# Issuing the binary layer's expert-weight matmuls one slot earlier in the tensor engine's staggered strip pipeline

A Trainium2 kernel in raw Bass, reviewed for correctness before it was run.

## The reference

~~~python
import numpy as np
import jax
import jax.numpy as jnp
def _softmax(x, axis=-1):
    return jax.nn.softmax(x, axis=axis)
def _gelu(x):
    return jax.nn.gelu(x, approximate=True)
def _silu(x):
    return jax.nn.silu(x)
def _sigmoid(x):
    return jax.nn.sigmoid(x)
def _layernorm(x, axis=-1, eps=1e-05):
    m = jnp.mean(x, axis=axis, keepdims=True)
    v = jnp.var(x, axis=axis, keepdims=True)
    return (x - m) / jnp.sqrt(v + eps)
def _scatter_add(tgt, idx, src, axis=0):
    return tgt.at[idx].add(src)
def _segment_sum(src, seg, n):
    return jax.ops.segment_sum(src, seg, n)
kernel_name = 'mk_vit_tower_d2_tok_img256_r4_cf2a62'
def setup_inputs(seed: int=0):
    np.random.seed(seed)
    _w = jnp.asarray
    def _rec_inputs():
        import jax
        import jax.numpy as jnp
        _rk = jax.random.key(seed)
        x = -0.000125008 + 0.999885 * jax.random.normal(jax.random.fold_in(_rk, 1), (4, 64, 64, 64), jnp.float32)
        return x
    x = _rec_inputs()
    def _L0_tok_setup():
        import jax, jax.numpy as jnp
        import numpy as np
        DIM = 64
        NH = 8
        WH, WW = (8, 8)
        def _rope_axis(x, axis):
            half = x.shape[-1]
            inv_freq = 1.0 / 10000.0 ** (jnp.arange(0, half, 2, dtype=jnp.float32) / half)
            pos = jnp.arange(x.shape[axis], dtype=jnp.float32)
            ang = pos[:, None] * inv_freq
            cos, sin = (jnp.cos(ang), jnp.sin(ang))
            shape = [1, 1, 1, ang.shape[-1]]
            shape[axis] = ang.shape[0]
            cos = cos.reshape(shape).astype(x.dtype)
            sin = sin.reshape(shape).astype(x.dtype)
            x1, x2 = (x[..., 0::2], x[..., 1::2])
            r1 = x1 * cos - x2 * sin
            r2 = x1 * sin + x2 * cos
            return jnp.stack([r1, r2], axis=-1).reshape(x.shape)
        def _rope2(x):
            half = x.shape[-1] // 2
            return jnp.concatenate([_rope_axis(x[..., :half], 1), _rope_axis(x[..., half:], 2)], axis=-1)
        key = jax.random.key(seed)
        ks = jax.random.split(key, 5)
        B, H, W, C = (32, 64, 64, DIM)
        s = 1.0 / np.sqrt(C)
        return {'x': jax.random.normal(ks[0], (B, H, W, C), dtype=jnp.float32), 'qkv_w': jax.random.uniform(ks[1], (3 * C, C), jnp.float32, -s, s), 'qkv_b': jax.random.uniform(ks[2], (3 * C,), jnp.float32, -s, s), 'proj_w': jax.random.uniform(ks[3], (C, C), jnp.float32, -s, s), 'proj_b': jax.random.uniform(ks[4], (C,), jnp.float32, -s, s)}
    _L0_tok_all = _L0_tok_setup()
    _L0_tok_in = {k: v for k, v in _L0_tok_all.items() if k in ('qkv_w', 'qkv_b', 'proj_w', 'proj_b')}
    del _L0_tok_all
    def _L0_attn_setup():
        import jax, jax.numpy as jnp
        import numpy as np
        import math
        B, N, DIM = (2, 1024, 64)
        NUM_HEADS = 8
        HEAD_DIM = DIM // NUM_HEADS
        WINDOW = 7
        def local_mask(seq_len: int, window_size: int=WINDOW) -> jnp.ndarray:
            grid = int(math.isqrt(seq_len))
            idx = jnp.arange(seq_len)
            row, col = (idx // grid, idx % grid)
            half = window_size // 2
            ok_row = jnp.abs(row[:, None] - row[None, :]) <= half
            ok_col = jnp.abs(col[:, None] - col[None, :]) <= half
            return ok_row & ok_col
        key = jax.random.key(seed)
        k1, k2, k3, k4 = jax.random.split(key, 4)
        x = jax.random.normal(k1, (B, N, DIM), dtype=jnp.float32)
        W_qkv = jax.random.normal(k2, (3 * DIM, DIM), dtype=jnp.float32) * DIM ** (-0.5)
        W_proj = jax.random.normal(k3, (DIM, DIM), dtype=jnp.float32) * DIM ** (-0.5)
        b_proj = jax.random.normal(k4, (DIM,), dtype=jnp.float32) * 0.01
        temperature = jnp.ones((1,), dtype=jnp.float32)
        return {'x': x, 'W_qkv': W_qkv, 'W_proj': W_proj, 'b_proj': b_proj, 'temperature': temperature}
    _L0_attn_all = _L0_attn_setup()
    _L0_attn_in = {k: v for k, v in _L0_attn_all.items() if k in ('W_qkv', 'W_proj', 'b_proj', 'temperature')}
    del _L0_attn_all
    def _L0_ffn_setup():
        import jax, jax.numpy as jnp
        import numpy as np
        B, T, IN_DIM = (64, 64, 64)
        HID, OUT_DIM = (128, 64)
        N_LAYERS, N_EXPERTS, N_SHARED = (2, 16, 1)
        key = jax.random.key(seed)
        ks = jax.random.split(key, 10)
        s = 0.02
        x = jax.random.normal(ks[0], (B, T, IN_DIM), dtype=jnp.float32)
        route_id = jax.random.randint(ks[1], (B,), 0, N_EXPERTS)
        Wi = jax.random.normal(ks[2], (HID, IN_DIM), dtype=jnp.float32) * s
        bi = jnp.zeros((HID,), dtype=jnp.float32)
        Wr = jax.random.normal(ks[3], (N_LAYERS, N_EXPERTS, HID, HID), dtype=jnp.float32) * s
        br = jax.random.normal(ks[4], (N_LAYERS, N_EXPERTS, HID), dtype=jnp.float32) * s
        Ws = jax.random.normal(ks[5], (N_LAYERS, N_SHARED, HID, HID), dtype=jnp.float32) * s
        bs = jax.random.normal(ks[6], (N_LAYERS, N_SHARED, HID), dtype=jnp.float32) * s
        Wo = jax.random.normal(ks[7], (OUT_DIM, HID), dtype=jnp.float32) * s
        bo = jnp.zeros((OUT_DIM,), dtype=jnp.float32)
        return {'x': x, 'route_id': route_id, 'Wi': Wi, 'bi': bi, 'Wr': Wr, 'br': br, 'Ws': Ws, 'bs': bs, 'Wo': Wo, 'bo': bo}
    _L0_ffn_all = _L0_ffn_setup()
    _L0_ffn_in = {k: v for k, v in _L0_ffn_all.items() if k in ('route_id', 'Wi', 'bi', 'Wr', 'br', 'Ws', 'bs', 'Wo', 'bo')}
    del _L0_ffn_all
    def _L1_attn_setup():
        import jax, jax.numpy as jnp
        import numpy as np
        EMBED_DIM = 64
        SEQ_LEN = 1024
        BATCH = 8
        ALPHA = 0.99
        key = jax.random.key(seed)
        k_x, k_w, k_b = jax.random.split(key, 3)
        x = jax.random.normal(k_x, (BATCH, SEQ_LEN, EMBED_DIM), dtype=jnp.float32)
        Wqkv = jax.random.normal(k_w, (EMBED_DIM, 3 * EMBED_DIM), dtype=jnp.float32) * EMBED_DIM ** (-0.5)
        bqkv = jax.random.normal(k_b, (3 * EMBED_DIM,), dtype=jnp.float32) * 0.02
        return {'x': x, 'Wqkv': Wqkv, 'bqkv': bqkv}
    _L1_attn_all = _L1_attn_setup()
    _L1_attn_in = {k: v for k, v in _L1_attn_all.items() if k in ('Wqkv', 'bqkv')}
    del _L1_attn_all
    def _L1_ffn_setup():
        import jax, jax.numpy as jnp
        import numpy as np
        B, H, E, IN, OUT = (1024, 1, 8, 64, 64)
        @jax.custom_vjp
        def bin_active(x):
            return jnp.sign(x)
        def _ba_fwd(x):
            return (jnp.sign(x), x)
        def _ba_bwd(x, g):
            return (g * (jnp.abs(x) <= 1.0).astype(g.dtype),)
        bin_active.defvjp(_ba_fwd, _ba_bwd)
        @jax.custom_vjp
        def bin_gate(x):
            return (x > 0.5).astype(x.dtype)
        def _bg_fwd(x):
            return ((x > 0.5).astype(x.dtype), None)
        def _bg_bwd(_, g):
            return (g,)
        bin_gate.defvjp(_bg_fwd, _bg_bwd)
        key = jax.random.key(seed)
        k1, k2, k3, k4, k5 = jax.random.split(key, 5)
        x = jax.random.normal(k1, (B, H, IN), dtype=jnp.float32)
        weight = jax.random.normal(k2, (H, E, IN, OUT), dtype=jnp.float32) * 0.05
        proj_w = jax.random.normal(k3, (E, IN), dtype=jnp.float32) * 0.05
        proj_b = jax.random.normal(k4, (E,), dtype=jnp.float32) * 0.05
        scale = jax.random.normal(k5, (H, 1, OUT), dtype=jnp.float32) * 0.1
        return {'x': x, 'weight': weight, 'proj_w': proj_w, 'proj_b': proj_b, 'scale': scale}
    _L1_ffn_all = _L1_ffn_setup()
    _L1_ffn_in = {k: v for k, v in _L1_ffn_all.items() if k in ('weight', 'proj_w', 'proj_b', 'scale')}
    del _L1_ffn_all
    return {'x': x, 'L0_tok_qkv_w': _L0_tok_in['qkv_w'], 'L0_tok_qkv_b': _L0_tok_in['qkv_b'], 'L0_tok_proj_w': _L0_tok_in['proj_w'], 'L0_tok_proj_b': _L0_tok_in['proj_b'], 'L0_attn_W_qkv': _L0_attn_in['W_qkv'], 'L0_attn_W_proj': _L0_attn_in['W_proj'], 'L0_attn_b_proj': _L0_attn_in['b_proj'], 'L0_attn_temperature': _L0_attn_in['temperature'], 'L0_ffn_route_id': _L0_ffn_in['route_id'], 'L0_ffn_Wi': _L0_ffn_in['Wi'], 'L0_ffn_bi': _L0_ffn_in['bi'], 'L0_ffn_Wr': _L0_ffn_in['Wr'], 'L0_ffn_br': _L0_ffn_in['br'], 'L0_ffn_Ws': _L0_ffn_in['Ws'], 'L0_ffn_bs': _L0_ffn_in['bs'], 'L0_ffn_Wo': _L0_ffn_in['Wo'], 'L0_ffn_bo': _L0_ffn_in['bo'], 'L1_attn_Wqkv': _L1_attn_in['Wqkv'], 'L1_attn_bqkv': _L1_attn_in['bqkv'], 'L1_ffn_weight': _L1_ffn_in['weight'], 'L1_ffn_proj_w': _L1_ffn_in['proj_w'], 'L1_ffn_proj_b': _L1_ffn_in['proj_b'], 'L1_ffn_scale': _L1_ffn_in['scale']}
def reference(x, L0_tok_qkv_w, L0_tok_qkv_b, L0_tok_proj_w, L0_tok_proj_b, L0_attn_W_qkv, L0_attn_W_proj, L0_attn_b_proj, L0_attn_temperature, L0_ffn_route_id, L0_ffn_Wi, L0_ffn_bi, L0_ffn_Wr, L0_ffn_br, L0_ffn_Ws, L0_ffn_bs, L0_ffn_Wo, L0_ffn_bo, L1_attn_Wqkv, L1_attn_bqkv, L1_ffn_weight, L1_ffn_proj_w, L1_ffn_proj_b, L1_ffn_scale):
    import jax
    import jax.numpy as jnp
    def _L0_tok_ref(x, qkv_w, qkv_b, proj_w, proj_b):
        import jax, jax.numpy as jnp
        import numpy as np
        DIM = 64
        NH = 8
        WH, WW = (8, 8)
        def _rope_axis(x, axis):
            half = x.shape[-1]
            inv_freq = 1.0 / 10000.0 ** (jnp.arange(0, half, 2, dtype=jnp.float32) / half)
            pos = jnp.arange(x.shape[axis], dtype=jnp.float32)
            ang = pos[:, None] * inv_freq
            cos, sin = (jnp.cos(ang), jnp.sin(ang))
            shape = [1, 1, 1, ang.shape[-1]]
            shape[axis] = ang.shape[0]
            cos = cos.reshape(shape).astype(x.dtype)
            sin = sin.reshape(shape).astype(x.dtype)
            x1, x2 = (x[..., 0::2], x[..., 1::2])
            r1 = x1 * cos - x2 * sin
            r2 = x1 * sin + x2 * cos
            return jnp.stack([r1, r2], axis=-1).reshape(x.shape)
        def _rope2(x):
            half = x.shape[-1] // 2
            return jnp.concatenate([_rope_axis(x[..., :half], 1), _rope_axis(x[..., half:], 2)], axis=-1)
        B, H, W, C = x.shape
        hd = C // NH
        N = WH * WW
        xw = x.reshape(B, H // WH, WH, W // WW, WW, C).transpose(0, 1, 3, 2, 4, 5).reshape(-1, N, C)
        qkv = xw @ qkv_w.T + qkv_b
        qkv = qkv.reshape(-1, N, 3, NH, hd).transpose(2, 0, 3, 1, 4)
        q, k, v = (qkv[0], qkv[1], qkv[2])
        q = _rope2(q.reshape(-1, WH, WW, hd)).reshape(-1, NH, N, hd)
        k = _rope2(k.reshape(-1, WH, WW, hd)).reshape(-1, NH, N, hd)
        scale = hd ** (-0.5)
        attn = jax.nn.softmax(q * scale @ jnp.swapaxes(k, -2, -1), axis=-1)
        out = (attn @ v).transpose(0, 2, 1, 3).reshape(-1, N, C)
        out = out.reshape(B, H // WH, W // WW, WH, WW, C).transpose(0, 1, 3, 2, 4, 5).reshape(B, H * W, C)
        return out @ proj_w.T + proj_b
    def _L0_attn_ref(x, W_qkv, W_proj, b_proj, temperature):
        import jax, jax.numpy as jnp
        import numpy as np
        import math
        B, N, DIM = (2, 1024, 64)
        NUM_HEADS = 8
        HEAD_DIM = DIM // NUM_HEADS
        WINDOW = 7
        def local_mask(seq_len: int, window_size: int=WINDOW) -> jnp.ndarray:
            grid = int(math.isqrt(seq_len))
            idx = jnp.arange(seq_len)
            row, col = (idx // grid, idx % grid)
            half = window_size // 2
            ok_row = jnp.abs(row[:, None] - row[None, :]) <= half
            ok_col = jnp.abs(col[:, None] - col[None, :]) <= half
            return ok_row & ok_col
        Bb, Nn, C = x.shape
        scale = HEAD_DIM ** (-0.5)
        qkv = (x @ W_qkv.T).reshape(Bb, Nn, 3, NUM_HEADS, HEAD_DIM)
        qkv = jnp.transpose(qkv, (2, 0, 3, 1, 4))
        q, k, v = (qkv[0], qkv[1], qkv[2])
        attn = jnp.einsum('bhqd,bhkd->bhqk', q, k) * (scale * temperature[0])
        mask = local_mask(Nn)
        attn = jnp.where(mask[None, None, :, :], attn, -jnp.inf)
        attn = jax.nn.softmax(attn, axis=-1)
        out = jnp.einsum('bhqk,bhkd->bhqd', attn, v)
        out = jnp.transpose(out, (0, 2, 1, 3)).reshape(Bb, Nn, C)
        return out @ W_proj.T + b_proj
    def _L0_ffn_ref(x, route_id, Wi, bi, Wr, br, Ws, bs, Wo, bo):
        import jax, jax.numpy as jnp
        import numpy as np
        B, T, IN_DIM = (64, 64, 64)
        HID, OUT_DIM = (128, 64)
        N_LAYERS, N_EXPERTS, N_SHARED = (2, 16, 1)
        flat = x.reshape(-1, x.shape[-1])
        n_tok = flat.shape[0]
        route = jnp.repeat(route_id, n_tok // route_id.shape[0])
        h = jax.nn.relu(flat @ Wi.T + bi)
        n_layers, n_experts = (Wr.shape[0], Wr.shape[1])
        for l in range(n_layers):
            shared = (jnp.einsum('nd,shd->snh', h, Ws[l]) + bs[l][:, None, :]).mean(axis=0)
            routed = jnp.zeros_like(h)
            for e in range(n_experts):
                ye = h @ Wr[l, e].T + br[l, e]
                routed = routed + jnp.where((route == e)[:, None], ye, 0.0)
            h = jax.nn.relu(shared + routed + h)
        out = h @ Wo.T + bo
        return out.reshape(*x.shape[:-1], out.shape[-1])
    def _L1_attn_ref(x, Wqkv, bqkv):
        import jax, jax.numpy as jnp
        import numpy as np
        EMBED_DIM = 64
        SEQ_LEN = 1024
        BATCH = 8
        ALPHA = 0.99
        bs, sl, d = x.shape
        qkv = x @ Wqkv + bqkv
        q, k, v = jnp.split(qkv, 3, axis=-1)
        i = jnp.arange(sl, dtype=jnp.float32)
        M = jnp.where(i[:, None] >= i[None, :], jnp.power(jnp.float32(ALPHA), i[:, None] - i[None, :]), 0.0)
        scores = jnp.einsum('bqd,bkd->bqk', q, k) / jnp.sqrt(jnp.float32(d))
        out = jnp.einsum('bqk,bkd->bqd', scores * M, v)
        return out
    def _L1_ffn_ref(x, weight, proj_w, proj_b, scale):
        import jax, jax.numpy as jnp
        import numpy as np
        B, H, E, IN, OUT = (1024, 1, 8, 64, 64)
        @jax.custom_vjp
        def bin_active(x):
            return jnp.sign(x)
        def _ba_fwd(x):
            return (jnp.sign(x), x)
        def _ba_bwd(x, g):
            return (g * (jnp.abs(x) <= 1.0).astype(g.dtype),)
        bin_active.defvjp(_ba_fwd, _ba_bwd)
        @jax.custom_vjp
        def bin_gate(x):
            return (x > 0.5).astype(x.dtype)
        def _bg_fwd(x):
            return ((x > 0.5).astype(x.dtype), None)
        def _bg_bwd(_, g):
            return (g,)
        bin_gate.defvjp(_bg_fwd, _bg_bwd)
        xh = jnp.transpose(x, (1, 0, 2))
        gate = jax.nn.sigmoid(jnp.einsum('hbi,ei->hbe', xh, proj_w) + proj_b)
        gate = bin_gate(gate)
        w = jnp.einsum('hbe,heio->hbio', gate, weight)
        xb = bin_active(xh)
        wb = bin_active(w)
        y = jnp.einsum('hbi,hbio->hbo', xb, wb)
        y = y * scale
        return jnp.transpose(y, (1, 0, 2))
    h = _L0_tok_ref(x, L0_tok_qkv_w, L0_tok_qkv_b, L0_tok_proj_w, L0_tok_proj_b)
    h = h + _L0_attn_ref(_layernorm(h, axis=-1), L0_attn_W_qkv, L0_attn_W_proj, L0_attn_b_proj, L0_attn_temperature)
    h = h + _L0_ffn_ref(_layernorm(h, axis=-1), L0_ffn_route_id, L0_ffn_Wi, L0_ffn_bi, L0_ffn_Wr, L0_ffn_br, L0_ffn_Ws, L0_ffn_bs, L0_ffn_Wo, L0_ffn_bo)
    h = h + _L1_attn_ref(_layernorm(h, axis=-1), L1_attn_Wqkv, L1_attn_bqkv)
    h = h + _L1_ffn_ref(_layernorm(h, axis=-1), L1_ffn_weight, L1_ffn_proj_w, L1_ffn_proj_b, L1_ffn_scale)
    return h
_drawn_inputs = setup_inputs
def setup_inputs(seed=0):
    import zlib
    import numpy as np
    out = dict(_drawn_inputs(seed))
    spreads = {'L0_ffn_bi': (0.0, 0.301), 'L0_ffn_bo': (0.0, 0.1)}
    factors = {'L0_attn_b_proj': 3.697,
     'L0_ffn_Wr': 6.292,
     'L0_ffn_br': 8.0,
     'L0_ffn_Ws': 5.34,
     'L0_ffn_bs': 8.0,
     'L1_ffn_weight': 8.0,
     'L1_ffn_proj_w': 8.0,
     'L1_ffn_proj_b': 27.645,
     'L1_ffn_scale': 8.0}
    for name, (base, spread) in spreads.items():
        noise = np.random.default_rng([zlib.crc32(name.encode()), seed]).standard_normal(out[name].shape)
        drawn = base * np.exp(spread * noise) if base else spread * noise
        out[name] = jnp.asarray(drawn.astype(out[name].dtype))
    for name, factor in factors.items():
        out[name] = (out[name] * factor).astype(out[name].dtype)
    return out
~~~

## The kernel before

This version passed the check below.

Parts that the change does not touch are left out, as marked.

~~~python
from contextlib import ExitStack
import numpy as np
import concourse.bass as bass
from concourse import mybir
F32 = mybir.dt.float32
BF16 = mybir.dt.bfloat16
I32 = mybir.dt.int32
ALU = mybir.AluOpType
ACT = mybir.ActivationFunctionType
AX = mybir.AxisListType
P = 128
B, H, W, C = 4, 64, 64, 64
NH, HD = 8, 8
TOK = B * H * W
TILES = TOK // P
WIN = 8
QP = 4
NQ = QP * QP
HALF = 3
KS = QP + 2 * HALF
NKL = KS * KS
NKT = WIN * WIN
PW = W + 2 * HALF
CMOD = 12
NAUG = KS + CMOD + 1
BIG = 1.0e9
HID, NEXP, NLAY = 128, 16, 2
KL_ROWS = C + NAUG
NG = 8
EPS = 1e-5
ALPHA = 0.99
STRIPS = H // QP
GP = 4
def shape_tables():
# ... lines 35 to 37 left out
    d = ch % HD
    half = HD // 2
    freq = (1.0 / 10000.0 ** (np.arange(0, half, 2, dtype=np.float32) / half)).astype(np.float32)
    f = freq[(d % half) // 2]
    wpos = np.arange(WIN * W)
    pos = np.where((d < half)[:, None], (wpos // WIN % WIN)[None, :], (wpos % WIN)[None, :])
    ang = (pos.astype(np.float32) * f[:, None]).astype(np.float32)
    cos, sin = np.cos(ang), np.sin(ang) * np.where(d % 2 == 0, -1.0, 1.0)[:, None]
# ... lines 46 to 78 left out
    t["decay_q"] = np.tile((ALPHA ** (i + 1) / np.sqrt(C))[None, :], (C, 2)).astype(np.float32)
# ... lines 80 to 82 left out
def build(nc, a, out):
    ctx = ExitStack()
    with ctx:
        def sb(name, shape, dt=F32):
            return ctx.enter_context(nc.sbuf_tensor(name, shape, dt))
        def sem(name):
            return ctx.enter_context(nc.semaphore(name))
        bank = {n: ctx.enter_context(nc.psum_tensor("ps_" + n, [P, 512], F32)) for n in ("T", "J1", "AV", "OT")}
        double = [ctx.enter_context(nc.psum_tensor("ps_D%d" % n, [P, 1024], F32)) for n in range(2)]
# ... lines 92 to 109 left out
        w_3 = sb("w_3", [P, 3, C * C * NG // P], BF16)
        w_parts = sb("w_parts", [P, C * C], BF16)
        pair_sel = sb("pair_sel", [P, 2], BF16)
        pair_f = sb("pair_f", [P, 2])
# ... lines 114 to 144 left out
        xb2 = sb("xb2", [P, 2, 256], BF16)
        g3 = sb("g3", [P, 2, 256], BF16)
        sgn, prod = sb("sgn", [P, 2, 1024], BF16), sb("prod", [P, 2, 1024], BF16)
        ys, yo = sb("ys", [P, 2, C]), sb("yo", [P, 2, C])
        kx_d = nc.dram_tensor("kx_d", (B, 2, C, PW * PW), F32, kind="Internal").ap()
        qs_d = nc.dram_tensor("qs_d", (C, TOK), F32, kind="Internal").ap()
# ... lines 151 to 173 left out
        L = named("pre", "stats", "mv", "veps", "rstd", "xn", "xT_ps", "xT_sb", "k_ps", "q_ps", "k_sb", "q_sb", "stored", "padded")
        FF = named("ffn", "stats", "mv", "veps", "rstd", "xn", "xT_ps", "xT_sb", "w_in", "hid_ps", "hid_sb", "out_ps", "h_done")
        RT = named("ret", "stats", "mv", "veps", "rstd", "xn", "xT_ps", "xT_sb", "qk_ps", "qk_sb", "kv_ps", "kd", "v", "qd", "s_ps",
                   "sd", "kv_sum", "state", "reset", "out_ps", "h_done")
        BN = named("bin", "stats", "mv", "veps", "rstd", "xn", "xT_ps", "xb", "xT_sb", "g_ps", "gates", "w_ps", "sign", "prod",
# ... lines 179 to 181 left out
        KL = C + NAUG
# ... lines 183 to 188 left out
        NKEY = {NKT: lambda p: p // 4, NKL: lambda p: p}
# ... lines 190 to 195 left out
        TOKC = dict(nv=1, s=T1, nk=NKT, np=32, ng=8, q=tok_q, k=tok_k, kv=P, v=lambda p: vsb[:, p // 4, :], at=tok_at)
        LOCC = dict(nv=2, s=T2, nk=NKL, np=16, ng=4, q=loc_q, k=loc_k, kv=NKL, v=lambda p: vsb[0:NKL, p, :], at=loc_at)
        onehot_v = onehot[:, :].rearrange("k (p n) -> k p n", p=32)
        S = [bank["S0"], bank["S1"]]
# ... lines 200 to 209 left out
        NT = TOK // 512
        NS = TOK // 256
        block = ctx.enter_context(nc.Block())
        @block.sync
        def _(sp):
# ... lines 215 to 271 left out
                    sp.dma_start(kst[C:KL, :], a["kaug"][bass.ds(s, 1), :, :].rearrange("a c n -> (a c) n")).then_inc(T2["k_in"], 16)
                    wait(sp, T2["scores"], i * LOCC["ng"])
                    for n in range(NH):
                        sp.dma_start(q_blocks[n * HD:(n + 1) * HD, 0:16, n, :],
                                     qs_d[n * HD:(n + 1) * HD, bass.ds(i * 256, 256)].rearrange("d (p q) -> d p q", q=NQ)).then_inc(T2["q_in"], 16)
            sp.wait_ge(s_prep, 2)
            sp.wait_ge(s_route, 4)
            sp.wait_ge(s_parts, 5)
            for k in range(3):
                for g in range(NG):
                    r = P // NG
                    sp.dma_start(w_parts[k * NG + g:k * NG + g + 1, :].rearrange("a (r n) -> a r n", r=r), w_3[g * r:(g + 1) * r, k:k + 1, :]).then_inc(s_moved, 16)
            def weights_in(i):
                wait(sp, FF["hid_sb"], i * 3)
                settle(sp)
                e = sp.value_load(route_x[0:1, bass.ds(i, 1)], min_val=0, max_val=NEXP)
                sp.dma_start(w_exp[:, :, :], experts[:, :, bass.ds(e, 1), :].rearrange("p l a n -> p l (a n)")).then_inc(FF["w_in"], 16)
            def store(i):
                wait(sp, BN["y"], i + 1)
                settle(sp)
                sp.dma_start(o_v[:, bass.ds(i * 2, 2), :], yo[:, :, :]).then_inc(BN["stored"], 16)
            def stores(j):
                if not isinstance(j, int) or j < NS:
                    weights_in(j)
                if not isinstance(j, int) or j >= 4:
                    store(j - 4)
            for j in range(4):
                stores(j)
            with sp.Fori(4, NS) as j:
                stores(j)
            for j in range(NS, NS + 4):
                stores(j)
            wait(sp, BN["stored"], 16 * NS)
        @block.gpsimd
        def _(gp):
            fills = [(xT[:, :], 0.0), (aT[:, :], 0.0), (xnT[0][:, :], 0.0), (xnT[1][:, :], 0.0), (xnT[2][:, :], 0.0), (xT[C:C + 1, :], 1.0), (aT[C:C + 1, :], 1.0), (xnT[0][C:C + 1, :], 1.0), (xnT[1][C:C + 1, :], 1.0), (xnT[2][C:C + 1, :], 1.0),
                     (ones_row[:, :], 0.0), (ones_row[0:1, :], 1.0), (minus_half[:, :], -0.5), (zeros[:, :], 0.0), (xpad[:, :], 0.0),
                     (kpad[:, :], 0.0), (vsb[:, :, :], 0.0), (vsb[:, :, C:C + 1], 1.0), (qexp[:, :], 0.0), (onehot[:, :], 0.0),
                     (kpatch[:, :], 0.0), (xpatch[:, :], 0.0), (prob[:, :, :], 0.0), (qk3[:, :], 0.0), (qd3[:, :], 0.0), (state[:, :, :], 0.0),
                     (g3[:, :, :], 0.0), (w_parts[:, :], 0.0), (m_sb[:, :], 0.0), (experts[:, :, NEXP:NEXP + 1, :], 0.0)]
            assert len(fills) == NCONST
            for n, (dst, value) in enumerate(fills):
                if n:
                    gp.wait_ge(s_const, n)
                gp.memset(dst, value).then_inc(s_const, 1)
            gp.wait_ge(s_const, NCONST)
            def patches(buf, n):
                v = buf[0:n, :]
                return bass.AP(v.tensor, v.offset, [list(v.ap[0]), [QP, 16], [PW, KS], [1, KS]])
            def inv_std(name, q, i, after):
                _, _, veps, rstd = ln_sb[name]
                wait(gp, *after)
                wait(gp, q["veps"], i + 1)
                gp.tensor_tensor(rstd[:, :], veps[:, :], minus_half[:, 0:veps.shape[1]], ALU.pow).then_inc(q["rstd"], 1)
            with gp.Fori(0, NT) as i:
                inv_std("pre", L, i, (L["rstd"], i))
            with gp.Fori(0, NS) as i:
                wait(gp, T2["k_in"], (i + 1) * 48)
                wait(gp, T2["k_patch"], i)
                wait(gp, T2["v_ps"], i * 2)
                settle(gp)
                gp.tensor_copy(xpatch[0:C, :].rearrange("c (p r w) -> c p r w", p=16, r=KS), patches(xst, C)).then_inc(T2["x_patch"], 1)
                wait(gp, T2["scores"], i * LOCC["ng"])
                settle(gp)
                wait(gp, T2["x_patch"], i + 1)
                settle(gp)
                gp.tensor_copy(kpatch[0:KL, :].rearrange("c (p r w) -> c p r w", p=16, r=KS), patches(kst, KL)).then_inc(T2["k_patch"], 1)
            def inv_stds(j):
                if not isinstance(j, int) or j < NS:
                    inv_std("ffn", FF, j, (BN["rstd"], j - 2))
                if not isinstance(j, int) or 1 <= j < NS + 1:
                    inv_std("ret", RT, j - 1, (FF["rstd"], j + 1, NS))
                if not isinstance(j, int) or j >= 2:
                    inv_std("bin", BN, j - 2, (RT["rstd"], j, NS))
            for j in range(2):
                inv_stds(j)
            with gp.Fori(2, NS) as j:
                inv_stds(j)
            for j in range(NS, NS + 2):
                inv_stds(j)
        @block.tensor
        def _(pe):
            def attention(c, i):
                q, nk, ng = c["s"], c["nk"], c["ng"]
                for g in range(ng):
                    wait(pe, q["max_done"], i * ng + g)
                    for u in range(GP):
                        mm = pe.matmul(bank["MX"][:, u * nk:(u + 1) * nk], c["q"](g * GP + u, True), c["k"](g * GP + u, True),
                                       start=True, stop=True)
                    mm.then_inc(q["max_scores"], 1)
                wait(pe, q["max_done"], (i + 1) * ng)
                pe.transpose(bank["T"][:, 0:P], m_sb[:, :], ident[:, :]).then_inc(q["maxT"], 1)
                wait(pe, q["negmax"], i + 1)
                def scores(g):
                    wait(pe, q["exp_done"], i * ng + g + 1)
                    settle(pe)
                    for u in range(GP):
                        o = S[g % 2][0:nk, u * P:(u + 1) * P]
                        pe.matmul(o, c["k"](g * GP + u, False), c["q"](g * GP + u, False), start=True, stop=False)
                        mm = pe.matmul(o, onehot_v[:, g * GP + u, 0:nk], mT[:, :], start=False, stop=True)
                    mm.then_inc(q["scores"], 1)
                def values(g):
                    wait(pe, q["exp_done"], i * ng + g + 3)
                    wait(pe, q["norm_done"], (i * ng + g) * 2)
                    for u in range(GP):
                        mm = pe.matmul(bank["AV"][:, u * P:(u + 1) * P], prob[0:c["kv"], g % 2, u * P:(u + 1) * P],
                                       c["v"](g * GP + u), start=True, stop=True)
                    mm.then_inc(q["av_done"], 1)
                def select(g):
                    wait(pe, q["norm_done"], (i * ng + g + 1) * 2)
                    for u in range(GP):
                        p = g * GP + u
                        r, w = c["at"](p)
                        o = bank["OT"][0:C, :].rearrange("c (r w) -> c r w", w=W)[:, r:r + QP, w:w + QP]
                        mm = pe.matmul(o, msk[:, g % 2, u * C:(u + 1) * C], selr[:, g % 2, u * NQ:(u + 1) * NQ], start=True, stop=True)
                    mm.then_inc(q["sel_done"], 1)
                for g in range(ng + 2):
                    if g < ng:
                        scores(g)
                    if 1 <= g <= ng:
                        if g == 1:
                            wait(pe, q["v_sb"], (i + 1) * c["nv"])
                        values(g - 1)
                    if g >= 2:
                        select(g - 2)
            def project(q, i, n, w):
                wait(pe, q["attn_out"], i + 1)
                wait(pe, q["h_done"], i)
                for t in range(n):
                    mm = pe.matmul(bank["J2"][:, t * C:(t + 1) * C], aT[:, t * P:(t + 1) * P], w[:, :], start=True, stop=True)
                mm.then_inc(q["proj"], 1)
            def turn(src, width, n, q, k):
                settle(pe)
                for t in range(n):
                    mm = pe.transpose(bank["T"][0:width, t * P:(t + 1) * P], src(t), ident[:, :])
                mm.then_inc(q[k], 1)
            pe.wait_ge(s_w, 16 * NLOADS)
            pe.wait_ge(s_const, NCONST)
            pe.wait_ge(s_prep, 3)
            with pe.Fori(0, NT) as i:
                wait(pe, T1["x_in"], (i + 1) * 16)
                wait(pe, T1["negmax"], i)
                turn(lambda t: xin[:, t, :], C, 4, T1, "xT_ps")
                wait(pe, T1["xT_sb"], i + 1)
                wait(pe, T1["h_done"], i)
                pe.matmul(bank["J1"][:, :], w_qk[:, :], xT[:, :], start=True, stop=True)
                pe.matmul(bank["J2"][:, :], w_qk_swap[:, :], xT[:, :], start=True, stop=True).then_inc(T1["qk_ps"], 1)
                wait(pe, T1["attn_out"], i)
                for n in range(8):
                    mm = pe.matmul(bank["OT"][0:NKT, n * C:(n + 1) * C], xT[:, n * NKT:(n + 1) * NKT], w_v1[:, :], start=True, stop=True)
                mm.then_inc(T1["v_ps"], 1)
                wait(pe, T1["v_sb"], i + 1)
                wait(pe, T1["q_in"], (i + 1) * 16 * NH)
                wait(pe, T1["rope"], (i + 1) * 3)
                attention(TOKC, i)
                project(T1, i, 4, w_p1)
            with pe.Fori(0, NT) as i:
                wait(pe, L["xn"], (i + 1) * 4)
                turn(lambda t: xn[:, t, :], C, 4, L, "xT_ps")
                wait(pe, L["xT_sb"], i + 2)
                wait(pe, L["k_sb"], i)
                wait(pe, L["q_sb"], i * 2)
                xw = xpad[:, :].rearrange("c (r w) -> c r w", w=PW)[:, :, HALF:HALF + W]
                settle(pe)
                pe.matmul(bank["J1"][0:C, :], w_k2[:, :], xw, start=True, stop=True).then_inc(L["k_ps"], 1)
                pe.matmul(bank["J2"][0:C, :], w_q2[:, :], xw, start=True, stop=True).then_inc(L["q_ps"], 1)
            with pe.Fori(0, NS) as i:
                wait(pe, T2["x_patch"], i + 1)
                wait(pe, T2["k_patch"], i + 1)
                wait(pe, T2["q_in"], (i + 1) * 16 * NH + 16)
                for hf in range(2):
                    if hf == 0:
                        wait(pe, T2["attn_out"], i)
                    else:
                        wait(pe, T2["v_sb"], i * 2 + 1)
                    for u in range(8):
                        p = hf * 8 + u
                        mm = pe.matmul(bank["OT"][0:NKL, u * C:(u + 1) * C], xpatch[:, p * NKL:(p + 1) * NKL], w_v2[:, :], start=True, stop=True)
                    mm.then_inc(T2["v_ps"], 1)
                wait(pe, T2["v_sb"], i * 2 + 2)
                attention(LOCC, i)
                project(T2, i, 2, w_p2)
            pe.wait_ge(s_moved, 16 * 3 * NG + 2)
            def strips(j, par):
                f, r, g, q = (inside(j - k) for k in range(4))
                def weights(k):
                    wait(pe, BN["sign"], (q) * 8 + k + 1)
                    for u in range(4):
                        mm = pe.matmul(double[k % 2][:, u * 256:(u + 1) * 256],
                                       w_parts[:, (k * 4 + u) * P:(k * 4 + u + 1) * P], g3[:, 1 - par, :], start=True, stop=True)
                    mm.then_inc(BN["w_ps"], 1)
                def reduce(k):
                    if k == 0:
                        wait(pe, BN["y_scaled"], q)
                    wait(pe, BN["prod"], q * 8 + k + 1)
                    for u in range(4):
                        for t in range(2):
                            mm = pe.matmul(bank["AV"][:, t * C + (k * 4 + u) * 2:t * C + (k * 4 + u) * 2 + 2],
                                           prod[:, k % 2, u * 256 + t * P:u * 256 + (t + 1) * P], pair_sel[:, :], start=True, stop=True)
                    mm.then_inc(BN["y_part"], 1)
                for k in range(8):
                    if q is not None:
                        if k == 0:
                            wait(pe, BN["gates"], q + 1)
                        weights(k)
                        if k:
                            reduce(k - 1)
                    if k == 0 and f is not None:
                        wait(pe, FF["xn"], (f + 1) * 2)
                        wait(pe, RT["state"], (f - 1) * 2, 2 * NS)
                        turn(lambda t: xn_f[:, t, :], C, 2, FF, "xT_ps")
                    if k == 1:
                        if f is not None:
                            wait(pe, FF["xT_sb"], f + 1)
                            wait(pe, FF["h_done"], f)
                            pe.matmul(bank["J1"][:, 0:256], w_i[:, :], xnT[0][:, :], start=True, stop=True).then_inc(FF["hid_ps"], 1)
                        if r is not None:
                            wait(pe, RT["xn"], (r + 1) * 2)
                            wait(pe, FF["xT_sb"], r + 2, NS)
                            turn(lambda t: xn_r[:, t, :], C, 2, RT, "xT_ps")
                    if k == 2:
                        if f is not None:
                            wait(pe, FF["w_in"], (f + 1) * 16)
                            wait(pe, FF["hid_sb"], f * 3 + 1)
                            pe.matmul(bank["J1"][:, 0:256], w_exp[:, 0, 0:HID], hidT[:, 0, :], start=True, stop=True).then_inc(FF["hid_ps"], 1)
                        if g is not None:
                            wait(pe, BN["xn"], (g + 1) * 2)
                            wait(pe, RT["xT_sb"], g + 2, NS)
                            turn(lambda t: xn2[:, t, :, :], P, 2, BN, "xT_ps")
                        if r is not None:
                            wait(pe, RT["xT_sb"], r + 1)
                            wait(pe, RT["h_done"], r)
                            settle(pe)
                            pe.matmul(bank["OT"][0:C, 0:256], w_q3[:, :], xnT[1][:, :], start=True, stop=True)
                            pe.matmul(bank["OT"][0:C, 256:512], w_k3[:, :], xnT[1][:, :], start=True, stop=True).then_inc(RT["qk_ps"], 1)
                    if k == 3:
                        if g is not None:
                            wait(pe, BN["xT_sb"], g + 1)
                            wait(pe, FF["hid_sb"], g * 3 + 8, 3 * NS)
                            settle(pe)
                            pe.matmul(bank["J1"][0:3 * NG, 0:256], w_gate[:, :], xnT[2][:, :], start=True, stop=True).then_inc(BN["g_ps"], 1)
                        if r is not None:
                            wait(pe, BN["xb"], r)
                            wait(pe, BN["xT_sb"], r)
                            for t in range(2):
                                mm = pe.matmul(bank["T"][:, t * P:(t + 1) * P], xnT[1][:, t * P:(t + 1) * P], w_kv3[:, :], start=True, stop=True)
                            mm.then_inc(RT["kv_ps"], 1)
                        if f is not None:
                            wait(pe, FF["hid_sb"], f * 3 + 2)
                            wait(pe, BN["gates"], f - 1)
                            pe.matmul(bank["J1"][:, 0:256], w_exp[:, 1, 0:HID], hidT[:, 1, :], start=True, stop=True).then_inc(FF["hid_ps"], 1)
                    if k == 4:
                        if r is not None:
                            wait(pe, RT["qk_sb"], r + 1)
                            for t in range(2):
                                mm = pe.matmul(bank["OT"][:, t * P:(t + 1) * P], qk3[:, 256 + t * P:256 + (t + 1) * P], qk3[:, t * P:(t + 1) * P],
                                               start=True, stop=True)
                            mm.then_inc(RT["s_ps"], 1)
                        if f is not None:
                            wait(pe, FF["hid_sb"], f * 3 + 3)
                            for t in range(2):
                                pe.matmul(bank["J1"][:, t * C:(t + 1) * C], hidT[:, 2, t * P:(t + 1) * P], w_o[:, :], start=True, stop=False)
                                mm = pe.matmul(bank["J1"][:, t * C:(t + 1) * C], ones_row[:, :], b_o[:, :], start=False, stop=True)
                            mm.then_inc(FF["out_ps"], 1)
                    if k == 6 and r is not None:
                        wait(pe, RT["kd"], r + 1)
                        wait(pe, RT["v"], r + 1)
                        wait(pe, RT["sd"], r + 1)
                        wait(pe, RT["qd"], r + 1)
                        wait(pe, RT["reset"], r + 1)
                        for t in range(2):
                            if t:
                                wait(pe, RT["state"], r * 2 + 1)
                                settle(pe)
                            pe.matmul(bank["T"][0:C, 0:C], kd3[:, t, :], v3[:, t, :], start=True, stop=True).then_inc(RT["kv_sum"], 1)
                            pe.matmul(bank["OT"][:, t * C:(t + 1) * C], sd3[:, t, :], v3[:, t, :], start=True, stop=False)
                            mm = pe.matmul(bank["OT"][:, t * C:(t + 1) * C], qd3[:, t * P:(t + 1) * P], state[:, t, :], start=False, stop=True)
                        mm.then_inc(RT["out_ps"], 1)
                if q is not None:
                    reduce(7)
            staggered(pe, strips)
        @block.scalar
        def _(act):
            def neg_max(c, i):
                q = c["s"]
                wait(act, q["maxT"], i + 1)
                act.activation(mT[:, :], bank["T"][:, 0:P], ACT.Copy, scale=-1.0).then_inc(q["negmax"], 1)
            def attention(c, i):
                q, nk, ng = c["s"], c["nk"], c["ng"]
                neg_max(c, i)
                for g in range(ng):
                    wait(act, q["scores"], i * ng + g + 1)
                    wait(act, q["av_done"], i * ng + g + 1)
                    act.activation(prob[0:nk, g % 2, :], S[g % 2][0:nk, :], ACT.Exp).then_inc(q["exp_done"], 1)
                wait(act, q["sel_done"], (i + 1) * ng + 2)
                n = c["np"] * NQ
                act.activation(aT[0:C, 0:n], bank["OT"][0:C, 0:n], ACT.Copy).then_inc(q["attn_out"], 1)
            act.wait_ge(s_w, 16 * NLOADS)
            act.wait_ge(s_const, NCONST)
            act.activation(rstd_warm[:, :], ident[:, 0:1], ACT.Exp)
            act.sem_inc(T1["exp_done"], 2)
            act.sem_inc(T2["exp_done"], 2)
            act.sem_inc(BN["sign"], 2)
            act.sem_inc(L["xT_sb"], 1)
            with act.Fori(0, NT) as i:
                wait(act, T1["xT_ps"], i + 1)
                act.activation(xT[0:C, :].rearrange("c (n r w) -> c n r w", n=8, r=WIN),
                               bank["T"][0:C, :].rearrange("c (r n w) -> c n r w", n=8, r=WIN), ACT.Copy).then_inc(T1["xT_sb"], 1)
                wait(act, T1["v_ps"], i + 1)
                act.activation(vsb[0:NKT, 0:8, 0:C], bank["OT"][0:NKT, :].rearrange("p (n c) -> p n c", c=C), ACT.Copy).then_inc(T1["v_sb"], 1)
                attention(TOKC, i)
            with act.Fori(0, NT) as i:
                wait(act, L["xT_ps"], i + 1)
                wait(act, L["stored"], i * 48)
                act.activation(xpad[0:C, :].rearrange("c (r w) -> c r w", w=PW)[:, :, HALF:HALF + W],
                               bank["T"][0:C, :].rearrange("c (r w) -> c r w", w=W), ACT.Copy).then_inc(L["xT_sb"], 1)
                wait(act, L["k_ps"], i + 1)
                act.activation(kpad[:, :].rearrange("c (r w) -> c r w", w=PW)[:, :, HALF:HALF + W],
                               bank["J1"][0:C, :].rearrange("c (r w) -> c r w", w=W), ACT.Copy).then_inc(L["k_sb"], 1)
            with act.Fori(0, NS) as i:
                for hf in range(2):
                    wait(act, T2["v_ps"], i * 2 + hf + 1)
                    act.activation(vsb[0:NKL, hf * 8:hf * 8 + 8, 0:C], bank["OT"][0:NKL, :].rearrange("p (n c) -> p n c", c=C), ACT.Copy).then_inc(T2["v_sb"], 1)
                attention(LOCC, i)
            def strips(j, par):
                f, r, g, q = (inside(j - k) for k in range(4))
                for k in range(8):
                    if q is not None:
                        wait(act, BN["w_ps"], q * 8 + k + 1)
                        wait(act, BN["prod"], q * 8 + k - 1)
                        act.activation(sgn[:, k % 2, :], double[k % 2][:, :], ACT.Sign).then_inc(BN["sign"], 1)
                    if k == 1:
                        if f is not None:
                            wait(act, FF["xT_ps"], f + 1)
                            act.activation(xnT[0][0:C, :], bank["T"][0:C, 0:256], ACT.Copy).then_inc(FF["xT_sb"], 1)
                    if k == 2:
                        if f is not None:
                            wait(act, FF["hid_ps"], f * 3 + 1)
                            wait(act, FF["out_ps"], f)
                            act.activation(hidT[:, 0, :], bank["J1"][:, 0:256], ACT.Relu).then_inc(FF["hid_sb"], 1)
                        if r is not None:
                            wait(act, RT["xT_ps"], r + 1)
                            act.activation(xnT[1][0:C, :], bank["T"][0:C, 0:256], ACT.Copy).then_inc(RT["xT_sb"], 1)
                    if k == 3:
                        if f is not None:
                            wait(act, FF["hid_ps"], f * 3 + 2)
                            act.activation(hidT[:, 1, :], bank["J1"][:, 0:256], ACT.Relu, bias=w_exp[:, 0, HID:HID + 1]).then_inc(FF["hid_sb"], 1)
                        if g is not None:
                            wait(act, BN["xT_ps"], g + 1)
                            wait(act, BN["prod"], (g - 1) * 8)
                            act.activation(xnT[2][0:C, :], bank["T"][0:C, 0:256], ACT.Copy).then_inc(BN["xT_sb"], 1)
                            act.activation(xb2[:, par, :], bank["T"][:, 0:256], ACT.Sign).then_inc(BN["xb"], 1)
                        if r is not None:
                            wait(act, RT["qk_ps"], r + 1)
                            act.activation(qk3[0:C, :], bank["OT"][0:C, :], ACT.Copy).then_inc(RT["qk_sb"], 1)
                    if k == 4:
                        if f is not None:
                            wait(act, FF["hid_ps"], f * 3 + 3)
                            act.activation(hidT[:, 2, :], bank["J1"][:, 0:256], ACT.Relu, bias=w_exp[:, 1, HID:HID + 1]).then_inc(FF["hid_sb"], 1)
                        if r is not None:
                            wait(act, RT["kv_ps"], r + 1)
                            wait(act, RT["kd"], r + 1)
                            act.activation(v3[:, :, :], bank["T"][:, 0:256].rearrange("p (t n) -> p t n", t=2)[:, :, C:2 * C], ACT.Copy).then_inc(RT["v"], 1)
            staggered(act, strips)
        @block.vector
        def _(dve):
            def attention(c, i):
                q, nk, ng = c["s"], c["nk"], c["ng"]
                wait(dve, q["maxT"], i)
                for g in range(ng):
                    wait(dve, q["max_scores"], i * ng + g + 1)
                    dve.tensor_reduce(m_sb[:, g * GP:(g + 1) * GP], bank["MX"][:, 0:GP * nk].rearrange("p (u n) -> p u n", u=GP),
                                      AX.X, ALU.max).then_inc(q["max_done"], 1)
                for g in range(ng):
                    v = bank["AV"][:, :].rearrange("p (u n) -> p u n", u=GP)
                    wait(dve, q["av_done"], i * ng + g + 3)
                    wait(dve, q["sel_done"], i * ng + g + 1)
                    dve.reciprocal(rec[:, g % 2, :], v[:, :, C]).then_inc(q["rec_done"], 1)
                    dve.tensor_tensor(msk[:, g % 2, :].rearrange("p (u n) -> p u n", u=GP), v[:, :, 0:C],
                                      headmask[:, :].rearrange("p (a n) -> p a n", a=1).broadcast_to((P, GP, C)), ALU.mult).then_inc(q["norm_done"], 1)
                    wait(dve, q["rec_done"], i * ng + g + 1)
                    dve.tensor_tensor(selr[:, g % 2, :].rearrange("p (u n) -> p u n", u=GP),
                                      sel[:, :].rearrange("p (a n) -> p a n", a=1).broadcast_to((P, GP, NQ)),
                                      rec[:, g % 2, :].rearrange("p (u a) -> p u a", a=1).broadcast_to((P, GP, NQ)), ALU.mult).then_inc(q["norm_done"], 1)
            def moments(name, q, i, src):
                stats, mv, veps, _ = ln_sb[name]
                n = stats.shape[1]
                for t in range(n):
                    dve.bn_stats(stats[:, t, :], src(t)).then_inc(q["stats"], 1)
                for t in range(n):
                    wait(dve, q["stats"], i * n + t + 1)
                    settle(dve)
# ... lines 664 to 709 left out
            with dve.Fori(0, NT) as i:
# ... lines 711 to 717 left out
                for pc in range(2):
                    def half(b):
                        return b[C:2 * C, :].rearrange("k (n r p c) -> k p n r c", n=16, r=QP, p=2)[:, pc, :, :, :]
                    dve.tensor_tensor(rot[C:2 * C, :].rearrange("k (n p r c) -> k p n r c", n=16, r=QP, p=2)[:, pc, :, :, :],
                                      half(t_cos), half(t_sin), ALU.add).then_inc(T1["rope"], 1)
                attention(TOKC, i)
                wait(dve, T1["proj"], i + 1)
# ... lines 725 to 740 left out
            def add_rows(i, ps, q):
                dve.tensor_tensor(rows(i * 2, 2), bank[ps][:, 0:128].rearrange("p (t c) -> p t c", t=2), rows(i * 2, 2), ALU.add).then_inc(q["h_done"], 1)
            def strips(j, par):
                f, r, g, q = (inside(j - k) for k in range(4))
                if f is not None:
                    moments("ffn", FF, f, row(f * 2))
                for k in range(8):
                    if q is not None:
                        wait(dve, BN["sign"], q * 8 + k + 3)
                        wait(dve, BN["y_part"], q * 8 + k - 1)
                        dve.tensor_tensor(prod[:, k % 2, :].rearrange("p (u n) -> p u n", u=4), sgn[:, k % 2, :].rearrange("p (u n) -> p u n", u=4),
                                          xb2[:, 1 - par:2 - par, :].broadcast_to((P, 4, 256)), ALU.mult).then_inc(BN["prod"], 1)
                    if k == 0:
                        if f is not None:
# ... lines 755 to 759 left out
                    if k == 1:
# ... lines 761 to 764 left out
                        if g is not None:
                            wait(dve, RT["h_done"], g + 1)
                            settle(dve)
                            moments("bin", BN, g, row(g * 2))
                    if k == 2 and g is not None:
                        normalize("bin", BN, g, row(g * 2), lambda t: xn2[:, t, :, :])
                    if k == 3:
                        if g is not None:
                            wait(dve, BN["g_ps"], g + 1)
                            wait(dve, BN["w_ps"], (g - 1) * 8)
                            dve.tensor_scalar(g3[0:3 * NG, par, :], bank["J1"][0:3 * NG, 0:256], 0.0, None, ALU.is_gt).then_inc(BN["gates"], 1)
                    if k == 4:
                        if r is not None:
# ... lines 778 to 783 left out
                    if k == 5:
# ... lines 785 to 788 left out
                        if f is not None:
                            wait(dve, FF["out_ps"], f + 1)
                            add_rows(f, "J1", FF)
                    if k == 6 and r is not None:
                        for t in range(2):
                            wait(dve, RT["kv_sum"], r * 2 + t + 1)
# ... lines 795 to 810 left out
NLOADS = 32
NSTRIP = TOK // 256
NCONST = 30
def _with_bias(w, b):
    return np.concatenate([w, b[None, :]], 0)
def kernel(x, L0_tok_qkv_w, L0_tok_qkv_b, L0_tok_proj_w, L0_tok_proj_b, L0_attn_W_qkv, L0_attn_W_proj, L0_attn_b_proj,
# ... lines 817 to 851 left out
    for k, v in arr.items():
        v = np.ascontiguousarray(v)
        arrays["in_" + k] = v
        aps[k] = nc.dram_tensor("in_" + k, v.shape, mybir.dt.from_np(v.dtype), kind="ExternalInput").ap()
    o = nc.dram_tensor("out_0", (B, H * W, C), F32, kind="ExternalOutput").ap()
# ... lines 857 to 859 left out
~~~

## The change

In the four-stage strip pipeline, the tensor engine builds the gated expert weights in eight groups per strip, and the scalar engine takes their signs. The change issues group k+1 in slot k, ahead of the reduction of group k-1. Group 0 of the next strip is issued in slot 7 of the current one, as soon as its gates exist. The scalar engine should then find its next PSUM pair already filled instead of waiting for the tensor engine to come round.

~~~diff
--- before.py
+++ after.py
@@ -453,13 +453,13 @@
                 project(T2, i, 2, w_p2)
             pe.wait_ge(s_moved, 16 * 3 * NG + 2)
             def strips(j, par):
                 f, r, g, q = (inside(j - k) for k in range(4))
-                def weights(k):
-                    wait(pe, BN["sign"], (q) * 8 + k + 1)
+                def weights(q, k, half):
+                    wait(pe, BN["sign"], q * 8 + k + 1)
                     for u in range(4):
                         mm = pe.matmul(double[k % 2][:, u * 256:(u + 1) * 256],
-                                       w_parts[:, (k * 4 + u) * P:(k * 4 + u + 1) * P], g3[:, 1 - par, :], start=True, stop=True)
+                                       w_parts[:, (k * 4 + u) * P:(k * 4 + u + 1) * P], g3[:, half, :], start=True, stop=True)
                     mm.then_inc(BN["w_ps"], 1)
                 def reduce(k):
                     if k == 0:
                         wait(pe, BN["y_scaled"], q)
@@ -469,14 +469,15 @@
                             mm = pe.matmul(bank["AV"][:, t * C + (k * 4 + u) * 2:t * C + (k * 4 + u) * 2 + 2],
                                            prod[:, k % 2, u * 256 + t * P:u * 256 + (t + 1) * P], pair_sel[:, :], start=True, stop=True)
                     mm.then_inc(BN["y_part"], 1)
                 for k in range(8):
-                    if q is not None:
-                        if k == 0:
-                            wait(pe, BN["gates"], q + 1)
-                        weights(k)
-                        if k:
-                            reduce(k - 1)
+                    if k < 7 and q is not None:
+                        weights(q, k + 1, 1 - par)
+                    if k == 7 and g is not None:
+                        wait(pe, BN["gates"], g + 1)
+                        weights(g, 0, par)
+                    if k and q is not None:
+                        reduce(k - 1)
                     if k == 0 and f is not None:
                         wait(pe, FF["xn"], (f + 1) * 2)
                         wait(pe, RT["state"], (f - 1) * 2, 2 * NS)
                         turn(lambda t: xn_f[:, t, :], C, 2, FF, "xT_ps")
~~~

## The check

The check is the build for the chip, then a run in the instruction-level simulator with its race detector on. The run must end, and the outputs must be finite and agree with the reference within bounds. The ways it can end:

A. it passes
B. a data race: two accesses to the same memory (SBUF, PSUM or DRAM) that nothing orders, a PSUM bank conflict among them
C. a semaphore race: a wait that different increments can meet, or an increment or clear that is not ordered with a wait and can change what the wait sees
D. deadlock or hang: instructions wait on each other for ever, whether the build finds the cycle, the simulator stops, or the run times out
E. NaN or inf turns up in an output or on the way
F. wrong values: finite, but they differ from the reference by more than the check allows
G. a read of memory that was never written or still holds another tile's data, or an access out of bounds
H. the build refuses the kernel: no space, an operand or instruction that the hardware rules do not allow, or a check of the builder such as low-precision accumulation
I. the chip stops the program with an error

## The review, before the run

**Which strip and which half.** Slot 7 of step j calls `weights(g, 0, par)` with g = j-2. In step j+1 that strip is q, so slots 0 to 6 issue groups 1 to 7 with `1 - par`, which is the same physical half because consecutive steps alternate `par`. The vector engine writes `g3[0:3 * NG, par, :]` for g in step j, so the halves agree.

**Group counts.** Strip 0 gets group 0 in step 2, where q is None but g is 0, and groups 1 to 7 in step 3. Strip NS-1 gets group 0 in step NS+1 and the rest in step NS+2, where g is None. Each strip gives eight `w_ps` increments in the old order, so the scalar wait `q * 8 + k + 1` still names the right group.

**PSUM pairs `double[0]` and `double[1]`.** Group n = 8q+k waits for `sign` >= n+1. With the initial `act.sem_inc(BN["sign"], 2)`, that means n-1 signs are done, so group n-2 has been read.
- Group (g,0) waits for 8g+1 = 8q+9, so sign (q,6), the last reader of `double[0]`, is finished.
- Group (q,1) waits for 8q+2, so sign (q-1,7), the last reader of `double[1]`, is finished.
- The first early write, in step 2, needs only `sign` >= 1, which holds. `gates` >= 1 also precedes it, as it preceded the first write before, so the attention phases have finished with these banks.

**`g3` reuse.** The read in slot 7 follows `wait(pe, BN["gates"], g + 1)`. Groups 1 to 7 follow it in program order. The next write to that half waits for `w_ps` >= `(g - 1) * 8`, which covers every group of the strip that last read it.

**Deadlock.** This deserves the least trust, since the tensor engine now waits one slot closer to the scalar engine.
- In slot k, group k+1 needs sign k-1, so the scalar engine must have passed its slots up to k-2. Its slot 4 needs `hid_ps` and `kv_ps` from tensor slot 3, and `kd`. Tensor slot 6 waits for sign 5, after all of those have been issued.
- `kd` sits in elided vector code. It must come no later than vector slot 4, because the vector engine's slot 5 opens with a wait on sign 5 and the older version would have hung too.
- Slot 7 needs sign (q,6) and the gates. Sign 6 needs group 6 (issued in slot 5) and prod 4. The gates come from vector slot 3, fed by the tensor engine's slot 3. Neither needs `reduce(6)` or `reduce(7)`.
- In slot 6, the `state` wait needs vector slot 6 and therefore prod 6. That needs group 6 and `reduce(4)`, both issued by slot 5.

**Orderings formerly implied by `w_ps`.** An increment now says less about tensor progress, so each scalar overwrite needs its own cover.
- `xnT[0..2]` are covered by the matching `xT_ps`, issued after the previous strip's reads.
- `hidT` is covered by `hid_ps` and `out_ps`. `qk3` is covered by `qk_ps`, which follows `RT["h_done"]`. `v3` is covered by `kv_ps`.
- `xb2` and `sgn` are covered by `prod`.
- The tensor engine has waited for at least as much as before at every point, so its writes to T, J1, OT and AV lose nothing.

**J1.** The gate read still precedes the third hidden matmul through `wait(pe, BN["gates"], f - 1)`, and f-1 equals g+1.

**AV, `prod`, `sgn`.** `reduce` keeps its order and waits. `prod` is guarded by `y_part`, `sgn` by `prod`, and AV by `y_scaled`.

**Shapes and numerics.** Group 7 ends at column 32 × 128 = 4096 of `w_parts`. Operands, dtypes and accumulation flags are unchanged. Rows 24 and up of `g3` and `w_parts` are still zero-filled before use.

The remaining doubt is the elided helpers and vector lines. The visible code gives them no new requirement.

A 0.91, B 0.03, C 0.01, D 0.03, E 0.002, F 0.01, G 0.003, H 0.004, I 0.001

Forecast: A

## The result

The version passed the check.

## Why

The run shows one thing: this version builds, ends, and agrees with the reference with the race detector on. No run with a line left out is shown. The orderings below are therefore read from code, and every slip named is not run.

**Which half of `g3`.** The vector engine writes strip g's gates in step j: `dve.tensor_scalar(g3[0:3 * NG, par, :], ...)`. The early group reads the same half, `weights(g, 0, par)`. One step later that strip is q, and `weights(q, k + 1, 1 - par)` names the same memory, as the older reads did. Passing `1 - par` for the early group would apply strip q's gates to strip g. Each group feeds eight output columns, so columns 0 to 7 would be finite and wrong.

**Gates ready.** `wait(pe, BN["gates"], g + 1)` stands before the early group. The gates depend on the `g_ps` matmul, which the tensor engine issues in slot 3, after the weights call at the head of that slot. The earliest place for this wait is therefore after that matmul, where slot 3 already has `wait(pe, BN["gates"], f - 1)`; the earliest slot head is that of slot 4. At the head of slot 3 the tensor engine would wait for gates whose matmul stands later in its own program: a hang.

**PSUM pairs.** The two pairs alternate by group. Group n waits for `sign` to reach n + 1, and two of those counts come from `act.sem_inc(BN["sign"], 2)`, so n - 1 signs are done and group n - 2 has been read. For the early group the helper now receives g, giving 8g + 1 = 8q + 9, which is seven finished signs of strip q. Sign (q,6) is the last reader of `double[0]`. A target counted from q, 8q + 1, would already be met. In step NS + 1, where r is None and tensor slot 6 has no `state` wait, the matmuls could then overwrite `double[0]` before that read. In steps with r, that `state` wait needs vector slot 6, as the review reads it, and so would still imply sign (q,6).

**Count of `w_ps`.** Each strip still gives eight increments in the same order: group 0 in slot 7 of one step, groups 1 to 7 in slots 0 to 6 of the next. The scalar wait `q * 8 + k + 1` keeps its meaning. The vector engine's wait for `(g - 1) * 8` before it rewrites a half of `g3` still covers all eight groups of strip g - 2, which last read that half.

**Ends of the pipeline.** In step 2, q is None and g is 0, so only the early group runs. Its `sign` target is 1, already met. In step NS + 2, g is None and q is NS - 1, so slots 0 to 6 issue its groups 1 to 7. Guarding slot 7 by q instead of g would leave out group 0 of strip 0, and in step NS + 2 it would reach `g + 1` with g None, a Python error before any run.

**No cycle.** Group k + 1 in slot k needs sign k - 1, so the scalar engine must have passed its slot k - 2. In the visible code, scalar slot m needs tensor work from slot m - 1 at the latest. For slot 6 that is scalar slot 4, whose `hid_ps` and `kv_ps` were issued in tensor slot 3.

**Not settled.** The bodies of `staggered`, `inside`, `wait` and `settle`, some vector lines, and the names laid over the two pairs are left out. Whether the scalar engine really idles less is not shown either.

## On a chip

The pass says nothing about time on a chip, or whether the earlier issue shortens the kernel; nothing shown measures either. The several `start=True` matmuls that `weights` and `reduce` put in one bank should stay harmless there: by the Trainium skill's page "PSUM — Partial Sum Buffer", such a matmul clears status bits over the bank and not data, and in the code none of these outputs is accumulated onto.

## The review in hindsight

The review forecast A and the run agrees. The deciding step was turning the new call into numbers: "Group (g,0) waits for 8g+1 = 8q+9, so sign (q,6), the last reader of `double[0]`, is finished." With the parity check on `g3`, that closed two of the places where an early write or read could have gone wrong.

The deadlock part was also useful. It followed the waits of slots 6 and 7 back to the tensor slots that must already have issued their work. It placed the elided `kd` code by noting that a later position would have hung the older version too.

It also asked what an earlier `w_ps` no longer implies for scalar overwrites, and named a separate cover for each buffer. No real flaw shows. It could have added that the new `gates` wait repeats `wait(pe, BN["gates"], f - 1)` of slot 3 whenever f is present, and has no such twin in the steps without f.

## What to carry to other kernels

When a producer is moved earlier across a pipeline-step boundary, recompute the strip number in its semaphore target, the parity of its buffer half, and the guard that says whether the strip exists. For each new or earlier wait, trace back through the other engines to the last of the waiter's own instructions that the increment depends on, and check that it stands earlier in the waiter's program. Then list what other engines had inferred from the moved increment, and find a separate wait for each buffer.
